# Layer norm, FSMN memory filter and ternary feed-forward with residual

A Trainium2 kernel in raw Bass, and a series of changes to it. Each change is traced through the code, then its result is given.

The kernel normalises 4,096 rows in eight chunks of 512, transposes each chunk on the Tensor engine, splits it into f32r high and low parts, projects it by `W1` into the filter layout `p`, and multiplies it by the ternarised weight. The padded taps pass through the DRAM tensor `taps_dram` into `runs`, from which GpSimd and Vector build banded matrices in four slots `T`; the Tensor engine applies these to `p` over three lags, and Scalar copies the sums into `y`. A last phase transposes `y` back, multiplies it by `W2` and adds the product to `x`, after GpSimd has added the feed-forward output, the constant rows and the edge correction. Each engine has one instruction queue; counting semaphores order every exchange between queues, and buffers indexed by `j`, `u` or `s` are reused after waits on their readers.

## The reference

~~~python
import numpy as np
import jax
import jax.numpy as jnp
def _softmax(x, axis=-1):
    return jax.nn.softmax(x, axis=axis)
def _gelu(x):
    return jax.nn.gelu(x, approximate=True)
def _silu(x):
    return jax.nn.silu(x)
def _sigmoid(x):
    return jax.nn.sigmoid(x)
def _layernorm(x, axis=-1, eps=1e-05):
    m = jnp.mean(x, axis=axis, keepdims=True)
    v = jnp.var(x, axis=axis, keepdims=True)
    return (x - m) / jnp.sqrt(v + eps)
def _scatter_add(tgt, idx, src, axis=0):
    return tgt.at[idx].add(src)
def _segment_sum(src, seg, n):
    return jax.ops.segment_sum(src, seg, n)
kernel_name = 'mk_prb_d1_jaxref_r4_a7c8ca'
def setup_inputs(seed: int=0):
    np.random.seed(seed)
    _w = jnp.asarray
    def _L0_attn_setup():
        import jax, jax.numpy as jnp
        import numpy as np
        B, T, D_IN, D_PROJ, D_OUT, MEM = (8, 512, 256, 256, 256, 40)
        def _fsmn_memory(p, memory_weights):
            M = memory_weights.shape[0] - 1
            b, t, d = p.shape
            rhs = memory_weights[1:][::-1].T[:, None, :]
            lhs = jnp.pad(p.transpose(0, 2, 1), ((0, 0), (0, 0), (M - 1, 0)))
            band = jax.lax.conv_general_dilated(lhs, rhs, window_strides=(1,), padding='VALID', feature_group_count=d, dimension_numbers=('NCH', 'OIH', 'NCH')).transpose(0, 2, 1)
            cs = jnp.cumsum(p, axis=1)
            band_sum = cs - jnp.pad(cs, ((0, 0), (M, 0), (0, 0)))[:, :t]
            total = cs[:, -1:]
            return band + memory_weights[0] * (total - band_sum)
        key = jax.random.key(seed)
        k1, k2, k3, k4 = jax.random.split(key, 4)
        x = jax.random.normal(k1, (B, T, D_IN), dtype=jnp.float32)
        lim1 = np.sqrt(6.0 / (D_IN + D_PROJ))
        lim2 = np.sqrt(6.0 / (D_PROJ + D_OUT))
        limm = np.sqrt(6.0 / (MEM + 1 + D_PROJ))
        W1 = jax.random.uniform(k2, (D_IN, D_PROJ), minval=-lim1, maxval=lim1, dtype=jnp.float32)
        W2 = jax.random.uniform(k3, (D_PROJ, D_OUT), minval=-lim2, maxval=lim2, dtype=jnp.float32)
        mw = jax.random.uniform(k4, (MEM + 1, D_PROJ), minval=-limm, maxval=limm, dtype=jnp.float32)
        mw = mw.at[0].set(0.0)
        bias1 = jnp.ones((D_PROJ,), dtype=jnp.float32)
        bias2 = jnp.ones((D_OUT,), dtype=jnp.float32)
        return {'input_data': x, 'W1': W1, 'bias1': bias1, 'W2': W2, 'bias2': bias2, 'memory_weights': mw}
    _L0_attn_in = _L0_attn_setup()
    def _L0_ffn_setup():
        import jax, jax.numpy as jnp
        import numpy as np
        THRESH_FACTOR = 0.7
        def ternary_quantize(w):
            delta = THRESH_FACTOR * jnp.mean(jnp.abs(w))
            return jnp.where(w > delta, 1.0, jnp.where(w < -delta, -1.0, 0.0)).astype(w.dtype)
        key = jax.random.key(seed)
        k1, k2, k3 = jax.random.split(key, 3)
        B, S, D_IN, D_OUT = (8, 1024, 256, 256)
        inp = {'input': jax.random.normal(k1, (B, S, D_IN), dtype=jnp.float32), 'weight': jax.random.normal(k2, (D_OUT, D_IN), dtype=jnp.float32) * (1.0 / np.sqrt(D_IN)), 'alpha': jnp.ones((1,), dtype=jnp.float32), 'bias': jax.random.normal(k3, (D_OUT,), dtype=jnp.float32) * (1.0 / np.sqrt(D_IN))}
        return inp
    _L0_ffn_in = _L0_ffn_setup()
    _d = {'L0_attn_input_data': _L0_attn_in['input_data'], 'L0_attn_W1': _L0_attn_in['W1'], 'L0_attn_bias1': _L0_attn_in['bias1'], 'L0_attn_W2': _L0_attn_in['W2'], 'L0_attn_bias2': _L0_attn_in['bias2'], 'L0_attn_memory_weights': _L0_attn_in['memory_weights'], 'L0_ffn_weight': _L0_ffn_in['weight'], 'L0_ffn_alpha': _L0_ffn_in['alpha'], 'L0_ffn_bias': _L0_ffn_in['bias']}
    _x0 = _d['L0_attn_input_data']
    _d['L0_attn_input_data'] = jax.random.normal(jax.random.fold_in(jax.random.key(seed), 1), (2, 2048, 256), dtype=_x0.dtype)
    del _x0
    return _d
def reference(L0_attn_input_data, L0_attn_W1, L0_attn_bias1, L0_attn_W2, L0_attn_bias2, L0_attn_memory_weights, L0_ffn_weight, L0_ffn_alpha, L0_ffn_bias):
    def _L0_attn_ref(input_data, W1, bias1, W2, bias2, memory_weights):
        import jax, jax.numpy as jnp
        import numpy as np
        B, T, D_IN, D_PROJ, D_OUT, MEM = (8, 512, 256, 256, 256, 40)
        def _fsmn_memory(p, memory_weights):
            M = memory_weights.shape[0] - 1
            b, t, d = p.shape
            rhs = memory_weights[1:][::-1].T[:, None, :]
            lhs = jnp.pad(p.transpose(0, 2, 1), ((0, 0), (0, 0), (M - 1, 0)))
            band = jax.lax.conv_general_dilated(lhs, rhs, window_strides=(1,), padding='VALID', feature_group_count=d, dimension_numbers=('NCH', 'OIH', 'NCH')).transpose(0, 2, 1)
            cs = jnp.cumsum(p, axis=1)
            band_sum = cs - jnp.pad(cs, ((0, 0), (M, 0), (0, 0)))[:, :t]
            total = cs[:, -1:]
            return band + memory_weights[0] * (total - band_sum)
        p = jnp.matmul(input_data, W1) + bias1
        p = _fsmn_memory(p, memory_weights)
        return jnp.matmul(p, W2) + bias2
    def _L0_ffn_ref(input, weight, alpha, bias):
        import jax, jax.numpy as jnp
        import numpy as np
        THRESH_FACTOR = 0.7
        def ternary_quantize(w):
            delta = THRESH_FACTOR * jnp.mean(jnp.abs(w))
            return jnp.where(w > delta, 1.0, jnp.where(w < -delta, -1.0, 0.0)).astype(w.dtype)
        w_ternary = ternary_quantize(weight)
        w_eff = w_ternary * alpha
        out = jnp.einsum('bsd,od->bso', input, w_eff) + bias
        return out
    x = L0_attn_input_data
    xn = _layernorm(x, axis=-1)
    x = x + _L0_attn_ref(xn, L0_attn_W1, L0_attn_bias1, L0_attn_W2, L0_attn_bias2, L0_attn_memory_weights) + _L0_ffn_ref(xn, L0_ffn_weight, L0_ffn_alpha, L0_ffn_bias)
    return x
_drawn_inputs = setup_inputs
def setup_inputs(seed=0):
    import zlib
    import numpy as np
    out = dict(_drawn_inputs(seed))
    spreads = {'L0_attn_bias1': (1.0, 0.6), 'L0_attn_bias2': (1.0, 0.6)}
    factors = {'L0_ffn_bias': 8.0}
    for name, (base, spread) in spreads.items():
        noise = np.random.default_rng([zlib.crc32(name.encode()), seed]).standard_normal(out[name].shape)
        drawn = base * np.exp(spread * noise) if base else spread * noise
        out[name] = jnp.asarray(drawn.astype(out[name].dtype))
    for name, factor in factors.items():
        out[name] = (out[name] * factor).astype(out[name].dtype)
    return out
~~~

## The kernel

This version passes the check below.

~~~python
import concourse.bass as bass
from concourse import mybir
from contextlib import ExitStack
def fsmn_ternary_layer(nc, x_in, W1_in, b1_in, W2_in, b2_in, mw_in, w_in, alpha_in, bias_in,
                       ident_in, tapsum_in, out):
    f32 = mybir.dt.float32
    f32r = mybir.dt.float32r
    ALU = mybir.AluOpType
    ACT = mybir.ActivationFunctionType
    AX = mybir.AxisListType
    B, S, D = x_in.shape
    TAPS = mw_in.shape[0] - 1
    P = 128
    KH = D // P
    TILES = B * S // P
    CH = 4
    N = CH * P
    CHUNKS = TILES // CH
    CPB = CHUNKS // B
    L = 32
    Q = P // L
    NB = S // L
    LAGS = (TAPS + L - 2) // L + 1
    LEAD = LAGS - 1
    G = KH * L
    GS = 4
    SLOTS = 4
    USES = G // GS // SLOTS
    EARLY = 2
    RUN = LAGS * L
    WROW = P
    assert L - 1 + RUN <= WROW
    C_TAPS, C_TAIL, C_SUM, C_MW0, C_B1, C_ALL = 0, TAPS, 2 * TAPS, 2 * TAPS + 1, 2 * TAPS + 2, 2 * TAPS + 3
    EPS = 1e-5
    THRESH = 0.7 / (D * D)
    x_dram = x_in.rearrange("b (t p) c -> p (b t) c", p=P)
    out_dram = out.rearrange("b (t p) c -> p (b t) c", p=P)
    taps_dram = nc.dram_tensor("padded_taps", [Q, G, WROW], f32, kind="Internal")
    ctx = ExitStack()
    with ctx:
        def sb(name, shape, dt=f32):
            return ctx.enter_context(nc.sbuf_tensor(name, shape, dt))
        def sem(name):
            return ctx.enter_context(nc.semaphore(name))
        x = sb("x", [P, TILES, D])
        p = sb("p", [P, G, B, LEAD + NB])
        runs = sb("runs", [P, G, RUN])
        T = [sb(f"T{s}", [P, GS, LAGS, Q, L]) for s in range(SLOTS)]
        y = sb("y", [P, G, B * NB])
        yT0 = p[:, 0:L, :, :].rearrange("p g b n -> p (g b n)")[:, 0:B * S]
        yT1 = [sb(f"yT1_{j}", [P, N]) for j in range(2)]
        xn = [sb(f"xn{j}", [P, CH, D]) for j in range(2)]
        hi = [[sb(f"hi{j}{h}", [P, N], f32r) for h in range(KH)] for j in range(2)]
        lo = [[sb(f"lo{j}{h}", [P, N], f32r) for h in range(KH)] for j in range(2)]
        ffn = [sb(f"ffn{u}", [P, 2 * D]) for u in range(2)]
        stats = [sb(f"stats{j}", [P, CH, 6]) for j in range(2)]
        meanvar = [sb(f"meanvar{j}", [P, CH, 2]) for j in range(2)]
        var = [sb(f"var{j}", [P, CH]) for j in range(2)]
        std = [sb(f"std{j}", [P, CH]) for j in range(2)]
        rinv = [sb(f"rinv{j}", [P, CH]) for j in range(2)]
        newt = [sb(f"newt{j}", [P, CH]) for j in range(2)]
        newt2 = [sb(f"newt2{j}", [P, CH]) for j in range(2)]
        rstd = [sb(f"rstd{j}", [P, CH]) for j in range(2)]
        shift = [sb(f"shift{j}", [P, CH]) for j in range(2)]
        ident = sb("ident", [P, P])
        ones = sb("ones", [P, P])
        tapsum = sb("tapsum", [TAPS + 2, C_ALL])
        mw = sb("mw", [TAPS + 2, D])
        W1 = sb("W1", [P, KH, D])
        W2 = sb("W2", [P, KH, D])
        W1h, W1l = sb("W1h", [P, KH, D], f32r), sb("W1l", [P, KH, D], f32r)
        W2h, W2l = sb("W2h", [P, KH, D], f32r), sb("W2l", [P, KH, D], f32r)
        w, tern = (ffn[u][:, :].rearrange("p (h d) -> p h d", h=KH) for u in range(2))
        wneg = yT1[0][:, :].rearrange("p (h d) -> p h d", h=KH)
        wabs = sb("wabs", [P, 1])
        warm = sb("warm", [P, 1])
        wT = sb("wT", [P, KH, D], f32r)
        delta = sb("delta", [P, 2])
        alpha = sb("alpha", [P, 1])
        biases = sb("biases", [P, 2, D])
        taps = sb("taps", [P, KH, C_ALL])
        wpad = sb("wpad", [P, KH, WROW])
        xsums = sb("xsums", [P, KH, CHUNKS])
        xsum = sb("xsum", [P, KH, B])
        total = sb("total", [P, KH, B])
        b1sum = sb("b1sum", [P, KH])
        const = sb("const", [P, KH, B])
        constT = sb("constT", [P, KH, B, P])
        tail = sb("tail", [P, KH, TAPS])
        biasrow = sb("biasrow", [P, D])
        rows = sb("rows", [P, B, D])
        edge = sb("edge", [TAPS, D])
        def bank(name):
            return ctx.enter_context(nc.psum_tensor(name, [P, N], f32))
        xT_ps = [bank(f"xT_ps{h}") for h in range(KH)]
        pT_ps = [bank(f"pT_ps{h}") for h in range(KH)]
        o_ps = [bank(f"o_ps{u}") for u in range(2)]
        y_ps = [bank(f"y_ps{u}") for u in range(2)]
        x_loaded = [sem(f"x_loaded{k}") for k in range(CHUNKS)]
        W1_loaded, ident_loaded, mw_loaded = sem("W1_loaded"), sem("ident_loaded"), sem("mw_loaded")
        w_loaded, W2_loaded, small_loaded = sem("w_loaded"), sem("W2_loaded"), sem("small_loaded")
        zeroed = sem("zeroed")
        taps_mm, taps_done, wpad_done, taps_stored = sem("taps_mm"), sem("taps_done"), sem("wpad_done"), sem("taps_stored")
        wabs_done, wsum_mm, delta_done, ndelta_done = sem("wabs_done"), sem("wsum_mm"), sem("delta_done"), sem("ndelta_done")
        wneg_done, tern_done, wT_mm, wT_done = sem("wneg_done"), sem("tern_done"), sem("wT_mm"), sem("wT_done")
        W1h_done, W1l_done, W2h_done, W2l_done = sem("W1h_done"), sem("W1l_done"), sem("W2h_done"), sem("W2l_done")
        runs_loaded = sem("runs_loaded")
        T_built = [sem(f"T_built{s}") for s in range(SLOTS)]
        stats_done, agg_done, var_done, std_done = sem("stats_done"), sem("agg_done"), sem("var_done"), sem("std_done")
        rinv_done, newt_done, newt2_done, rstd_done = sem("rinv_done"), sem("newt_done"), sem("newt2_done"), sem("rstd_done")
        shift_done, xn_done = sem("shift_done"), sem("xn_done")
        xT_mm = [sem(f"xT_mm{h}") for h in range(KH)]
        hi_done = [sem(f"hi_done{h}") for h in range(KH)]
        lo_done = [sem(f"lo_done{h}") for h in range(KH)]
        pT_mm = [sem(f"pT_mm{h}") for h in range(KH)]
        p_done = [sem(f"p_done{h}") for h in range(KH)]
        o_mm = [sem(f"o_mm{u}") for u in range(2)]
        o_taken = [sem(f"o_taken{u}") for u in range(2)]
        ffn_added = [sem(f"ffn_added{u}") for u in range(2)]
        xsum_done, total_mm, const_a, const_done = sem("xsum_done"), sem("total_mm"), sem("const_a"), sem("const_done")
        constT_done, tail_done, rows_mm, edge_mm = sem("constT_done"), sem("tail_done"), sem("rows_mm"), sem("edge_mm")
        biasrow_done, rows_done, edge_done, rows_added, edge_added = (
            sem("biasrow_done"), sem("rows_done"), sem("edge_done"), sem("rows_added"), sem("edge_added"))
        y_mm = [sem(f"y_mm{u}") for u in range(2)]
        y_done = [sem(f"y_done{u}") for u in range(2)]
        yT0_done, yT1_done = sem("yT0_done"), sem("yT1_done")
        yhi_done = [sem(f"yhi_done{h}") for h in range(KH)]
        ylo_done = [sem(f"ylo_done{h}") for h in range(KH)]
        out_done = [sem(f"out_done{u}") for u in range(2)]
        out_stored = sem("out_stored")
        ds = bass.ds
        chunk_tiles = lambda k, first=0, count=CH: ds(k * CH + first, count)
        block = ctx.enter_context(nc.Block())
        def build_T(engine, s, q, use):
            rows_q = slice(q * L, (q + 1) * L)
            engine.tensor_copy(T[s][rows_q, :, :, q, :],
                               runs[rows_q, ds(use * (SLOTS * GS) + s * GS, GS), :].rearrange("p g (l j) -> p g l j", j=L)
                               ).then_inc(T_built[s], 1)
        @block.sync
        def _(sp):
            def load_x(k):
                sp.dma_start(x[:, k * CH:(k + 1) * CH, :], x_dram[:, k * CH:(k + 1) * CH, :]).then_inc(x_loaded[k], 16)
            load_x(0)
            sp.dma_start(ident[:, :], ident_in).then_inc(ident_loaded, 16)
            sp.dma_start(W1[:, :, :], W1_in.rearrange("(h p) c -> p h c", p=P)).then_inc(W1_loaded, 16)
            load_x(1)
            sp.dma_start(w, w_in.rearrange("(h p) d -> p h d", p=P)).then_inc(w_loaded, 16)
            sp.dma_start(mw[0:TAPS + 1, :], mw_in).then_inc(mw_loaded, 16)
            sp.dma_start(mw[TAPS + 1:TAPS + 2, :], b1_in.rearrange("(a c) -> a c", a=1)).then_inc(mw_loaded, 16)
            sp.dma_start(tapsum[:, :], tapsum_in).then_inc(mw_loaded, 16)
            for k in range(2, CHUNKS // 2):
                load_x(k)
            sp.wait_ge(wpad_done, 1)
            for q in range(Q):
                sp.dma_start(taps_dram[q, :, :].rearrange("(h r) x -> r h x", h=KH),
                             wpad[q * L:(q + 1) * L, :, :]).then_inc(taps_stored, 16)
            for k in range(CHUNKS // 2, CHUNKS // 2 + 2):
                load_x(k)
            sp.wait_ge(taps_stored, 16 * Q)
            for q in range(Q):
                sp.dma_start(runs[q * L:(q + 1) * L, :, :],
                             bass.AP(tensor=taps_dram, offset=q * G * WROW, ap=[[1, L], [WROW, G], [1, RUN]])
                             ).then_inc(runs_loaded, 16)
            for k in range(CHUNKS // 2 + 2, CHUNKS):
                load_x(k)
            sp.dma_start(W2[:, :, :], W2_in.rearrange("(h p) c -> p h c", p=P)).then_inc(W2_loaded, 16)
            with sp.Fori(0, CHUNKS) as k:
                for u in range(2):
                    sp.wait_ge(out_done[u], k + 1)
                    sp.dma_start(out_dram[:, chunk_tiles(k, 2 * u, 2), :], x[:, chunk_tiles(k, 2 * u, 2), :]
                                 ).then_inc(out_stored, 16)
            sp.wait_ge(out_stored, 16 * 2 * CHUNKS)
        @block.gpsimd
        def _(pool):
            nc.gpsimd.memset(ones[:, :], 1.0).then_inc(zeroed, 1)
            nc.gpsimd.memset(wpad[:, :, :], 0.0).then_inc(zeroed, 1)
            for s in range(SLOTS):
                nc.gpsimd.memset(T[s][:, :, :, :, :], 0.0).then_inc(zeroed, 1)
            nc.gpsimd.memset(p[:, :, :, 0:LEAD], 0.0).then_inc(zeroed, 1)
            pool.dma_start(alpha[:, :], alpha_in.partition_broadcast(P)).then_inc(small_loaded, 16)
            pool.dma_start(biases[:, 0, :], b2_in.partition_broadcast(P)).then_inc(small_loaded, 16)
            pool.dma_start(biases[:, 1, :], bias_in.partition_broadcast(P)).then_inc(small_loaded, 16)
            pool.wait_ge(small_loaded, 16 * 3)
            nc.gpsimd.tensor_tensor(biasrow[:, :], biases[:, 0, :], biases[:, 1, :], ALU.add).then_inc(biasrow_done, 1)
            builds = [(s, q) for s in range(EARLY) for q in range(Q)]
            assert len(builds) <= 2 * (CHUNKS - 1)
            def first_builds(some):
                for s, q in some:
                    if q:
                        pool.wait_ge(T_built[s], q)
                    elif s:
                        pool.wait_ge(T_built[s - 1], Q)
                    build_T(nc.gpsimd, s, q, 0)
                if some:
                    s, q = some[-1]
                    pool.wait_ge(T_built[s], q + 1)
            for k in range(CHUNKS):
                if k == 1:
                    pool.wait_ge(runs_loaded, 16 * Q)
                    pool.wait_ge(zeroed, 3 + SLOTS)
                    pool.wait_ge(biasrow_done, 1)
                if k:
                    pool.wait_ge(ffn_added[1], k)
                    first_builds(builds[(k - 1) * 2:k * 2])
                for u in range(2):
                    pool.wait_ge(o_taken[u], k + 1)
                    at = x[:, chunk_tiles(k, 2 * u, 2), :]
                    nc.gpsimd.tensor_tensor(at, at, ffn[u][:, :].rearrange("p (t c) -> p t c", t=2),
                                            ALU.add).then_inc(ffn_added[u], 1)
            pool.wait_ge(ffn_added[1], CHUNKS)
            pool.wait_ge(rows_done, 1)
            for b in range(B):
                with pool.Fori(0, 2 * CPB) as k:
                    at = x[:, ds(k * 2 + b * (2 * 2 * CPB), 2), :]
                    pool.wait_ge(ffn_added[1], CHUNKS)
                    nc.gpsimd.tensor_tensor(at, at, rows[:, b:b + 1, :].to_broadcast([P, 2, D]),
                                            ALU.add).then_inc(rows_added, 1)
            pool.wait_ge(edge_done, 1)
            pool.wait_ge(rows_added, 2 * CHUNKS)
            for b in range(B):
                at = x[0:TAPS, b * CPB * CH, :]
                if b:
                    pool.wait_ge(edge_added, b)
                nc.gpsimd.tensor_tensor(at, at, edge[:, :], ALU.add).then_inc(edge_added, 1)
            pool.wait_ge(edge_added, B)
            def y_low(k, j):
                pool.wait_ge(yhi_done[0], k + 1)
                nc.gpsimd.tensor_tensor(lo[j][0][:, :], yT0[:, ds(k * N, N)], hi[j][0][:, :].bitcast(f32),
                                        ALU.subtract).then_inc(ylo_done[0], 1)
            with pool.Fori(0, CHUNKS // 2) as i:
                for j in range(2):
                    y_low(2 * i + j, j)
        @block.scalar
        def _(act):
            def root(k, j):
                act.wait_ge(var_done, k + 1)
                nc.scalar.activation(std[j][:, :], var[j][:, :], ACT.Sqrt).then_inc(std_done, 1)
            def normalise(k, j, reused):
                act.wait_ge(shift_done, k + 1)
                if reused:
                    act.wait_ge(xT_mm[KH - 1], k - 1)
                for t in range(CH):
                    last = nc.scalar.activation(xn[j][:, t, :], x[:, k * CH + t, :], ACT.Identity,
                                                bias=shift[j][:, t:t + 1], scale=rstd[j][:, t:t + 1])
                last.then_inc(xn_done, 1)
            def x_high(k, j, reused):
                for h in range(KH):
                    act.wait_ge(xT_mm[h], k + 1)
                    if reused and h == 0:
                        act.wait_ge(o_mm[1], k - 1)
                    nc.scalar.activation(hi[j][h][:, :], xT_ps[h][:, :], ACT.Copy,
                                         accum_out=xsums[:, h, ds(k, 1)]).then_inc(hi_done[h], 1)
            def take_ffn(k):
                for u in range(2):
                    act.wait_ge(o_mm[u], k + 1)
                    act.wait_ge(ffn_added[u], k)
                    nc.scalar.activation(ffn[u][:, :], o_ps[u][:, :], ACT.Copy,
                                         scale=alpha[:, 0:1]).then_inc(o_taken[u], 1)
            act.wait_ge(zeroed, 1)
            nc.scalar.activation(warm[:, :], ones[:, 0:1], ACT.Sqrt)
            root(0, 0)
            act.wait_ge(W1_loaded, 16)
            nc.scalar.activation(W1h[:, :, :], W1[:, :, :], ACT.Copy).then_inc(W1h_done, 1)
            normalise(0, 0, False)
            root(1, 1)
            act.wait_ge(w_loaded, 16)
            nc.scalar.activation(wneg, w, ACT.Abs, accum_out=wabs[:, 0:1]).then_inc(wabs_done, 1)
            x_high(0, 0, False)
            act.wait_ge(wT_mm, 1)
            nc.scalar.activation(wT[:, :, :], y_ps[1][:, :].rearrange("p (h o) -> p h o", h=KH),
                                 ACT.Copy).then_inc(wT_done, 1)
            act.wait_ge(small_loaded, 16 * 3)
            def first_phase(k, j, more=2):
                if more >= 1:
                    normalise(k + 1, 1 - j, True)
                if more >= 2:
                    root(k + 2, j)
                if more >= 1:
                    x_high(k + 1, 1 - j, True)
                take_ffn(k)
            for j in range(2):
                first_phase(j, j)
            with act.Fori(1, CHUNKS // 2 - 1) as i:
                for j in range(2):
                    first_phase(2 * i + j, j)
            first_phase(CHUNKS - 2, 0, more=1)
            first_phase(CHUNKS - 1, 1, more=0)
            act.wait_ge(W2_loaded, 16)
            nc.scalar.activation(W2h[:, :, :], W2[:, :, :], ACT.Copy).then_inc(W2h_done, 1)
            def take_y(i, s):
                act.wait_ge(y_mm[s % 2], i * (SLOTS // 2) + s // 2 + 1)
                nc.scalar.activation(y[:, ds(i * (SLOTS * GS) + s * GS, GS), :],
                                     y_ps[s % 2][:, :].rearrange("p (g n) -> p g n", g=GS),
                                     ACT.Copy).then_inc(y_done[s % 2], 1)
            with act.Fori(0, USES) as i:
                for s in range(SLOTS):
                    take_y(i, s)
            def y_high(k, j):
                act.wait_ge(o_mm[1], k + CHUNKS - 1)
                act.wait_ge(yT0_done, k + 1)
                nc.scalar.activation(hi[j][0][:, :], yT0[:, ds(k * N, N)], ACT.Copy).then_inc(yhi_done[0], 1)
                act.wait_ge(yT1_done, k + 1)
                nc.scalar.activation(hi[j][1][:, :], yT1[j][:, :], ACT.Copy).then_inc(yhi_done[1], 1)
            with act.Fori(0, CHUNKS // 2) as i:
                for j in range(2):
                    y_high(2 * i + j, j)
        @block.vector
        def _(dve):
            V = nc.vector
            def statistics(k, j):
                dve.wait_ge(x_loaded[k], 16)
                for t in range(CH):
                    last = V.bn_stats(stats[j][:, t, :], x[:, k * CH + t, :])
                last.then_inc(stats_done, 1)
                dve.wait_ge(stats_done, k + 1)
                for t in range(CH):
                    last = V.bn_aggr(meanvar[j][:, t, :], stats[j][:, t, :])
                last.then_inc(agg_done, 1)
                dve.wait_ge(agg_done, k + 1)
                V.tensor_scalar(var[j][:, :], meanvar[j][:, :, 1], EPS, None, ALU.add).then_inc(var_done, 1)
            def invert(k, j):
                dve.wait_ge(std_done, k + 1)
                V.reciprocal(rinv[j][:, :], std[j][:, :]).then_inc(rinv_done, 1)
            def newton_a(k, j):
                dve.wait_ge(rinv_done, k + 1)
                V.scalar_tensor_tensor(newt[j][:, :], rinv[j][:, :], -0.5, rinv[j][:, :],
                                       ALU.mult, ALU.mult).then_inc(newt_done, 1)
            def newton_b(k, j):
                dve.wait_ge(newt_done, k + 1)
                V.tensor_tensor(newt2[j][:, :], newt[j][:, :], var[j][:, :], ALU.mult).then_inc(newt2_done, 1)
            def newton_c(k, j):
                dve.wait_ge(newt2_done, k + 1)
                V.scalar_tensor_tensor(rstd[j][:, :], newt2[j][:, :], 1.5, rinv[j][:, :],
                                       ALU.add, ALU.mult).then_inc(rstd_done, 1)
            def shifts(k, j):
                dve.wait_ge(rstd_done, k + 1)
                V.scalar_tensor_tensor(shift[j][:, :], meanvar[j][:, :, 0], -1.0, rstd[j][:, :],
                                       ALU.mult, ALU.mult).then_inc(shift_done, 1)
            def x_low(k, j, h):
                dve.wait_ge(hi_done[h], k + 1)
                V.tensor_tensor(lo[j][h][:, :], xT_ps[h][:, :], hi[j][h][:, :].bitcast(f32),
                                ALU.subtract).then_inc(lo_done[h], 1)
            def to_filter_layout(k, h):
                dve.wait_ge(pT_mm[h], k + 1)
                dst = p[:, h * L:(h + 1) * L, ds(k // CPB, 1), ds((k % CPB) * (N // L) + LEAD, N // L)]
                V.transpose(dst.rearrange("p r b n -> p (b n) r"),
                            pT_ps[h][:, :].rearrange("p (n i) -> p n i", i=L)[:, :, ::-1]).then_inc(p_done[h], 1)
            statistics(0, 0)
            invert(0, 0)
            newton_a(0, 0)
            newton_b(0, 0)
            newton_c(0, 0)
            shifts(0, 0)
            statistics(1, 1)
            dve.wait_ge(W1h_done, 1)
            V.tensor_tensor(W1l[:, :, :], W1[:, :, :], W1h[:, :, :].bitcast(f32), ALU.subtract).then_inc(W1l_done, 1)
            invert(1, 1)
            newton_a(1, 1)
            dve.wait_ge(zeroed, 2)
            dve.wait_ge(taps_mm, 1)
            V.tensor_copy(wpad[:, :, L - 1:L - 1 + TAPS],
                          y_ps[0][:, 0:KH * C_ALL].rearrange("p (h c) -> p h c", h=KH)[:, :, 0:TAPS]).then_inc(wpad_done, 1)
            V.tensor_copy(taps[:, :, :], y_ps[0][:, 0:KH * C_ALL].rearrange("p (h c) -> p h c", h=KH)).then_inc(taps_done, 1)
            newton_b(1, 1)
            newton_c(1, 1)
            shifts(1, 1)
            x_low(0, 0, 0)
            x_low(0, 0, 1)
            dve.wait_ge(wsum_mm, 1)
            V.tensor_scalar(delta[:, 0:1], y_ps[1][:, 0:1], THRESH, None, ALU.mult).then_inc(delta_done, 1)
            V.tensor_scalar(delta[:, 1:2], y_ps[1][:, 0:1], -THRESH, None, ALU.mult).then_inc(ndelta_done, 1)
            dve.wait_ge(ndelta_done, 1)
            V.tensor_scalar(wneg, w, delta[:, 1:2], None, ALU.is_lt).then_inc(wneg_done, 1)
            dve.wait_ge(wneg_done, 1)
            V.scalar_tensor_tensor(tern, w, delta[:, 0:1], wneg, ALU.is_gt, ALU.subtract).then_inc(tern_done, 1)
            def first_phase(k, j, more=2):
                if more >= 2:
                    statistics(k + 2, j)
                to_filter_layout(k, 0)
                if more >= 2:
                    invert(k + 2, j)
                to_filter_layout(k, 1)
                if more >= 2:
                    newton_a(k + 2, j)
                if more >= 1:
                    x_low(k + 1, 1 - j, 0)
                if more >= 2:
                    newton_b(k + 2, j)
                if more >= 1:
                    x_low(k + 1, 1 - j, 1)
                if more >= 2:
                    newton_c(k + 2, j)
                    shifts(k + 2, j)
            for k in range(CHUNKS - 2):
                first_phase(k, k % 2)
            first_phase(CHUNKS - 2, 0, more=1)
            V.tensor_reduce(xsum[:, :, :], xsums[:, :, :].rearrange("p h (b k) -> p h b k", b=B),
                            axis=AX.X, op=ALU.add).then_inc(xsum_done, 1)
            first_phase(CHUNKS - 1, 1, more=0)
            V.tensor_tensor(b1sum[:, :], taps[:, :, C_B1], taps[:, :, C_SUM], ALU.mult).then_inc(const_a, 1)
            for h in range(KH):
                last = V.tensor_scalar(tail[:, h, :], taps[:, h, C_TAIL:C_TAIL + TAPS], taps[:, h, C_B1:C_B1 + 1], None, ALU.mult)
            last.then_inc(tail_done, 1)
            dve.wait_ge(total_mm, 1)
            for h in range(KH):
                V.scalar_tensor_tensor(total[:, h, :], taps[:, h, C_B1:C_B1 + 1].to_broadcast([P, B]), float(S),
                                       xT_ps[0][:, B * h:B * h + B], ALU.mult, ALU.add).then_inc(const_a, 1)
            dve.wait_ge(const_a, 1 + KH)
            for h in range(KH):
                V.tensor_scalar(const[:, h, :], total[:, h, :], taps[:, h, C_MW0:C_MW0 + 1], b1sum[:, h:h + 1],
                                ALU.mult, ALU.add).then_inc(const_done, 1)
            dve.wait_ge(const_done, KH)
            V.tensor_copy(constT[:, :, :, :], const[:, :, :].unsqueeze(3).to_broadcast([P, KH, B, P])).then_inc(constT_done, 1)
            dve.wait_ge(rows_mm, 1)
            dve.wait_ge(biasrow_done, 1)
            for b in range(B):
                last = V.tensor_tensor(rows[:, b, :], xT_ps[1][:, b * D:(b + 1) * D], biasrow[:, :], ALU.add)
            last.then_inc(rows_done, 1)
            dve.wait_ge(edge_mm, 1)
            V.tensor_copy(edge[:, :], pT_ps[0][0:TAPS, 0:D]).then_inc(edge_done, 1)
            def from_filter_layout(dst, k, h):
                src = y[:, h * L:(h + 1) * L, ds(k * (N // L), N // L)].rearrange("p r n -> p n r")
                return V.transpose(dst.rearrange("p (n i) -> p n i", i=L), src)
            dve.wait_ge(runs_loaded, 16 * Q)
            dve.wait_ge(zeroed, 3 + SLOTS)
            for s in range(EARLY, SLOTS):
                for q in range(Q):
                    build_T(V, s, q, 0)
            def rebuild_slot(i, s):
                dve.wait_ge(y_mm[s % 2], (i - 1) * (SLOTS // 2) + s // 2 + 1)
                for q in range(Q):
                    build_T(V, s, q, i)
            assert USES // KH + 1 == USES - 1
            with dve.Fori(1, USES - 1) as i:
                for s in range(SLOTS):
                    rebuild_slot(i, s)
            dve.wait_ge(W2h_done, 1)
            V.tensor_tensor(W2l[:, :, :], W2[:, :, :], W2h[:, :, :].bitcast(f32), ALU.subtract).then_inc(W2l_done, 1)
            for u in range(2):
                dve.wait_ge(y_done[u], G // GS // KH // 2)
            for s in range(SLOTS):
                rebuild_slot(USES - 1, s)
                for k in range(s * CHUNKS // SLOTS, (s + 1) * CHUNKS // SLOTS):
                    from_filter_layout(yT0[:, ds(k * N, N)], k, 0).then_inc(yT0_done, 1)
            for u in range(2):
                dve.wait_ge(y_done[u], G // GS // 2)
            def y_second_half(k, j):
                from_filter_layout(yT1[j][:, :], k, 1).then_inc(yT1_done, 1)
                dve.wait_ge(yhi_done[1], k + 1)
                V.tensor_tensor(lo[j][1][:, :], yT1[j][:, :], hi[j][1][:, :].bitcast(f32),
                                ALU.subtract).then_inc(ylo_done[1], 1)
            def finish(k):
                for u in range(2):
                    dve.wait_ge(o_mm[u], k + CHUNKS + 1)
                    at = x[:, chunk_tiles(k, 2 * u, 2), :]
                    V.tensor_tensor(at, o_ps[u][:, :].rearrange("p (t c) -> p t c", t=2), at,
                                    ALU.add).then_inc(out_done[u], 1)
            y_second_half(0, 0)
            dve.wait_ge(rows_added, 2 * CHUNKS)
            dve.wait_ge(edge_added, B)
            for k in range(CHUNKS):
                if k + 1 < CHUNKS:
                    y_second_half(k + 1, (k + 1) % 2)
                finish(k)
        @block.tensor
        def _(pe):
            mm = nc.tensor.matmul
            def transposes(k, j):
                pe.wait_ge(xn_done, k + 1)
                for h in range(KH):
                    pe.wait_ge(lo_done[h], k)
                    for t in range(CH):
                        last = nc.tensor.transpose(xT_ps[h][:, t * P:(t + 1) * P], xn[j][:, t, h * P:(h + 1) * P], ident[:, :])
                    last.then_inc(xT_mm[h], 1)
            def project(k, j):
                for h in range(KH):
                    pe.wait_ge(p_done[h], k)
                    hs = slice(h * P, (h + 1) * P)
                    for d in range(KH):
                        if h == 0:
                            pe.wait_ge(hi_done[d], k + 1)
                        mm(pT_ps[h][:, :], W1h[:, d, hs], hi[j][d][:, :], start=(d == 0), stop=False)
                        mm(pT_ps[h][:, :], W1l[:, d, hs], hi[j][d][:, :], start=False, stop=False)
                    for d in range(KH):
                        if h == 0:
                            pe.wait_ge(lo_done[d], k + 1)
                        last = mm(pT_ps[h][:, :], W1h[:, d, hs], lo[j][d][:, :], start=False, stop=(d == KH - 1))
                    last.then_inc(pT_mm[h], 1)
            def feed_forward(k, j):
                for u in range(2):
                    pe.wait_ge(o_taken[u], k)
                    for t in range(2):
                        cols = slice((2 * u + t) * P, (2 * u + t + 1) * P)
                        for d in range(KH):
                            mm(o_ps[u][:, t * D:(t + 1) * D], hi[j][d][:, cols], wT[:, d, :], start=(d == 0), stop=False)
                            last = mm(o_ps[u][:, t * D:(t + 1) * D], lo[j][d][:, cols], wT[:, d, :],
                                      start=False, stop=(d == KH - 1))
                    last.then_inc(o_mm[u], 1)
            pe.wait_ge(ident_loaded, 16)
            transposes(0, 0)
            pe.wait_ge(zeroed, 1)
            pe.wait_ge(wabs_done, 1)
            mm(y_ps[1][:, 0:1], ones[:, :], wabs[:, :], start=True, stop=True).then_inc(wsum_mm, 1)
            pe.wait_ge(mw_loaded, 16 * 3)
            for h in range(KH):
                last = mm(y_ps[0][:, h * C_ALL:(h + 1) * C_ALL], mw[:, h * P:(h + 1) * P], tapsum[:, :], start=True, stop=True)
            last.then_inc(taps_mm, 1)
            pe.wait_ge(W1l_done, 1)
            pe.wait_ge(W1h_done, 1)
            def first_phase(k, j, more=True):
                project(k, j)
                if more:
                    transposes(k + 1, 1 - j)
                feed_forward(k, j)
            project(0, 0)
            pe.wait_ge(tern_done, 1)
            for d in range(KH):
                for o in range(KH):
                    last = nc.tensor.transpose(y_ps[1][:, d * D + o * P:d * D + (o + 1) * P], tern[:, o, d * P:(d + 1) * P], ident[:, :])
            last.then_inc(wT_mm, 1)
            transposes(1, 1)
            pe.wait_ge(wT_done, 1)
            feed_forward(0, 0)
            first_phase(1, 1)
            with pe.Fori(1, CHUNKS // 2 - 1) as i:
                for j in range(2):
                    first_phase(2 * i + j, j)
            first_phase(CHUNKS - 2, 0)
            first_phase(CHUNKS - 1, 1, more=False)
            pe.wait_ge(xsum_done, 1)
            for h in range(KH):
                for d in range(KH):
                    last = mm(xT_ps[0][:, B * h:B * h + B], W1[:, d, h * P:(h + 1) * P], xsum[:, d, :],
                              start=(d == 0), stop=(d == KH - 1))
            last.then_inc(total_mm, 1)
            def filter_slot(i, s):
                pe.wait_ge(T_built[s], Q * (i + 1))
                pe.wait_ge(y_done[s % 2], i * (SLOTS // 2) + s // 2)
                for g in range(GS):
                    for lag in range(LAGS):
                        moving = p[:, ds(i * (SLOTS * GS) + s * GS + g, 1), :, LEAD - lag:LEAD - lag + NB]
                        last = mm(y_ps[s % 2][:, g * B * NB:(g + 1) * B * NB], T[s][:, g, lag, :, :].rearrange("p q j -> p (q j)"),
                                  moving.rearrange("p g b n -> p (g b) n"), start=(lag == 0), stop=(lag == LAGS - 1))
                last.then_inc(y_mm[s % 2], 1)
            for h in range(KH):
                pe.wait_ge(p_done[h], CHUNKS)
            pe.wait_ge(zeroed, 3 + SLOTS)
            filter_slot(0, 0)
            pe.wait_ge(W2_loaded, 16)
            pe.wait_ge(constT_done, 1)
            pe.wait_ge(tail_done, 1)
            for b in range(B):
                for h in range(KH):
                    last = mm(xT_ps[1][:, b * D:(b + 1) * D], constT[:, h, b, :], W2[:, h, :], start=(h == 0), stop=(h == KH - 1))
            last.then_inc(rows_mm, 1)
            for h in range(KH):
                last = mm(pT_ps[0][0:TAPS, 0:D], tail[:, h, :], W2[:, h, :], start=(h == 0), stop=(h == KH - 1))
            last.then_inc(edge_mm, 1)
            for s in range(1, SLOTS):
                filter_slot(0, s)
            with pe.Fori(1, USES) as i:
                for s in range(SLOTS):
                    filter_slot(i, s)
            pe.wait_ge(W2l_done, 1)
            for u in range(2):
                pe.wait_ge(o_taken[u], CHUNKS)
            def output(k, j):
                for h in range(KH):
                    pe.wait_ge(yhi_done[h], k + 1)
                    pe.wait_ge(ylo_done[h], k + 1)
                for u in range(2):
                    pe.wait_ge(out_done[u], k)
                    for t in range(2):
                        cols = slice((2 * u + t) * P, (2 * u + t + 1) * P)
                        dst = o_ps[u][:, t * D:(t + 1) * D]
                        for h in range(KH):
                            mm(dst, hi[j][h][:, cols], W2h[:, h, :], start=(h == 0), stop=False)
                            mm(dst, hi[j][h][:, cols], W2l[:, h, :], start=False, stop=False)
                            last = mm(dst, lo[j][h][:, cols], W2h[:, h, :], start=False, stop=(h == KH - 1))
                    last.then_inc(o_mm[u], 1)
            for j in range(2):
                output(j, j)
            with pe.Fori(1, CHUNKS // 2) as i:
                for j in range(2):
                    output(2 * i + j, j)
_INS = ["L0_attn_input_data", "L0_attn_W1", "L0_attn_bias1", "L0_attn_W2", "L0_attn_bias2",
        "L0_attn_memory_weights", "L0_ffn_weight", "L0_ffn_alpha", "L0_ffn_bias"]
def _constants(taps):
    import numpy as np
    m = np.zeros((taps + 2, 2 * taps + 3), np.float32)
    for d in range(taps):
        m[1 + d, d] = 1
        m[0, d] = -1
        m[1 + d, taps:taps + d] = -1
        m[0, taps + d] = taps - 1 - d
    m[1:taps + 1, 2 * taps] = 1
    m[0, 2 * taps] = -taps
    m[0, 2 * taps + 1] = 1
    m[taps + 1, 2 * taps + 2] = 1
    return {"ident": np.eye(128, dtype=np.float32), "tapsum": m}
def kernel(**inputs):
    import numpy as np
    import concourse.bacc as bacc
    from concourse.bass_utils import run_bass_kernel_spmd
    nc = bacc.Bacc("TRN2", target_bir_lowering=False, num_devices=1)
    arrays, args = {}, []
    consts = _constants(inputs["L0_attn_memory_weights"].shape[0] - 1)
    for name, a in [(n, inputs[n]) for n in _INS] + list(consts.items()):
        a = np.ascontiguousarray(a)
        arrays[f"in_{name}_dram"] = a
        args.append(nc.dram_tensor(f"in_{name}_dram", a.shape, mybir.dt.from_np(a.dtype), kind="ExternalInput").ap())
    shape = inputs["L0_attn_input_data"].shape
    args.append(nc.dram_tensor("out_dram", shape, mybir.dt.float32, kind="ExternalOutput").ap())
    fsmn_ternary_layer(nc, *args)
    r = run_bass_kernel_spmd(nc, [arrays], core_ids=[0])
    return r.results[0]["out_dram"]
~~~

## The check

Each version is built for the chip and then run in the instruction-level simulator with its race detector on. The run must end, and the outputs must be finite and agree with the reference within bounds. A version can fail by a data race (a PSUM bank conflict among them), a semaphore race, a deadlock, NaN or inf, wrong values, a read of memory that it has not written, or a refusal by the build. The simulator fills memory that was never written with NaN and refuses most reads of bytes that still belong to an earlier tile.

## Change 1, to the kernel above

~~~diff
--- before.py
+++ after.py
@@ -373,6 +373,15 @@
             V.tensor_scalar(wneg, w, delta[:, 1:2], None, ALU.is_lt).then_inc(wneg_done, 1)
             dve.wait_ge(wneg_done, 1)
             V.scalar_tensor_tensor(tern, w, delta[:, 0:1], wneg, ALU.is_gt, ALU.subtract).then_inc(tern_done, 1)
+            x_low(0, 0, 0)
+            x_low(0, 0, 1)
+            invert(1, 1)
+            newton_a(1, 1)
+            newton_b(1, 1)
+            newton_c(1, 1)
+            shifts(1, 1)
+            dve.wait_ge(W2h_done, 1)
+            V.tensor_tensor(W2l[:, :, :], W2[:, :, :], W2h[:, :, :].bitcast(f32), ALU.subtract).then_inc(W2l_done, 1)
             def first_phase(k, j, more=2):
                 if more >= 2:
                     statistics(k + 2, j)
@@ -421,11 +430,6 @@
             def from_filter_layout(dst, k, h):
                 src = y[:, h * L:(h + 1) * L, ds(k * (N // L), N // L)].rearrange("p r n -> p n r")
                 return V.transpose(dst.rearrange("p (n i) -> p n i", i=L), src)
-            dve.wait_ge(runs_loaded, 16 * Q)
-            dve.wait_ge(zeroed, 3 + SLOTS)
-            for s in range(EARLY, SLOTS):
-                for q in range(Q):
-                    build_T(V, s, q, 0)
             def rebuild_slot(i, s):
                 dve.wait_ge(y_mm[s % 2], (i - 1) * (SLOTS // 2) + s // 2 + 1)
                 for q in range(Q):
~~~

The change adds, after `tern` on the Vector queue, further calls of `x_low`, `invert`, the Newton steps and `shifts`, plus a `W2l` subtract, and removes the builds of slots `EARLY` to `SLOTS - 1`. Two things are to be checked: whether `W2h_done` can be reached before the Vector queue runs `first_phase`, and whether every `T_built[s]` reaches the count that `filter_slot(0, s)` waits for.

`W2h_done` is incremented once, by the Scalar queue after its last `first_phase`. That queue's `root(2, 0)` waits for `var_done` at 3, and the third increment comes from `statistics(k + 2, j)` in the Vector queue's `first_phase(0, 0)`, now behind the `W2h_done` wait. That is a circle.

`filter_slot(0, s)` waits for `T_built[s]` at 4. GpSimd builds slots 0 and 1; `T_built[2]` stays at 0, because `rebuild_slot(1, 2)` waits for `y_mm[0]` at 2, which needs `filter_slot(0, 2)`. That is a second circle.

Both lie behind the repeated `x_low(0, 0, 0)`. It rewrites `lo[0][0]` after waiting only for `hi_done[0]` at 1, long satisfied. The first `x_low` released `project(0, 0)`, whose matmuls into `pT_ps[0]` and `pT_ps[1]` both read `lo[0][0]`. The Vector queue has waited for `taps_mm` and `wsum_mm`, signalled by matmuls issued before `project(0, 0)`, so neither covers those reads. The rewrite races with them, and it is met before either circle.

Verdict: it fails with a data race.

Result: the version failed with a data race.

~~~text
RaceCondition: Single-core race (core 0)
WRITE(lo00) without proper synchronization with prior op READ(lo00) which is PE instruction #22, but this WRITE is only synchronized with PE instructions through #11.
Prior Instruction I-1135 :  PE Matmult out=[dt.float32@pT_ps1_set:[[512, 128], [1, 512]]] in=[dt.float32r@lo00_set:[[512, 128], [1, 512]], dt.float32r@W1h_set+128:[[512, 128], [1, 128]]] start_tensor_calc=False stop_tensor_calc=False tile_size=(128, 128) tile_position=(0, 0) 
Current Instruction I-641 : DVE TensorTensor wait:S[hi_done0]>=1 out=[dt.float32r@lo00_set:[[512, 128], [1, 512]]] in=[dt.float32@xT_ps0_set:[[512, 128], [1, 512]], dt.float32@hi00_set:[[512, 128], [1, 512]]] op=AluOpType.subtract  update:S[lo_done0]++1
~~~

## Change 2, to the kernel above

~~~diff
--- before.py
+++ after.py
@@ -201,13 +201,14 @@
                     pool.wait_ge(biasrow_done, 1)
                 if k:
                     pool.wait_ge(ffn_added[1], k)
-                    first_builds(builds[(k - 1) * 2:k * 2])
+                    first_builds(builds[(k - 1) * 3:k * 3])
                 for u in range(2):
                     pool.wait_ge(o_taken[u], k + 1)
                     at = x[:, chunk_tiles(k, 2 * u, 2), :]
                     nc.gpsimd.tensor_tensor(at, at, ffn[u][:, :].rearrange("p (t c) -> p t c", t=2),
                                             ALU.add).then_inc(ffn_added[u], 1)
             pool.wait_ge(ffn_added[1], CHUNKS)
+            assert len(builds) <= 3 * (CHUNKS - 1)
             pool.wait_ge(rows_done, 1)
             for b in range(B):
                 with pool.Fori(0, 2 * CPB) as k:
~~~

The change makes the GpSimd queue issue its first `T` builds three per chunk instead of two and adds an assertion on their number. Two things are to be checked: whether the new slices of `builds` cover every pair of `s` and `q` exactly once and in order, and whether the `T_built` waits in `first_builds` still order each build after the one before it across the new group boundaries.

`builds` holds `EARLY` times `Q`, that is 2 × 4 = 8 pairs, with `s` outermost. The slice `builds[(k - 1) * 3:k * 3]` gives entries 0 to 2 at `k` = 1, 3 to 5 at `k` = 2, 6 and 7 at `k` = 3, and nothing for `k` = 4 to 7. Each pair appears once and in order, and the new assertion compares 8 with 21. `T_built[0]` and `T_built[1]` each reach the 4 that `filter_slot(0, 0)` and `filter_slot(0, 1)` need.

Group one ends with (0, 2) and waits for `T_built[0]` at 3. Group two opens with (0, 3), which waits for 3 again; (1, 0) waits for `T_built[0]` at 4, (1, 1) waits for `T_built[1]` at 1, and the group closes on 2. Group three waits for 2, then 3, and closes on 4. An empty group skips `some[-1]`. The waits for `runs_loaded` at 64 and `zeroed` at 7 still stand at `k == 1`, before the first build, so every build reads landed data and follows its memset.

Verdict: it passes the check.

Result: the version passed the check.

## Change 3, to the kernel above

~~~diff
--- before.py
+++ after.py
@@ -269,6 +269,15 @@
             act.wait_ge(wT_mm, 1)
             nc.scalar.activation(wT[:, :, :], y_ps[1][:, :].rearrange("p (h o) -> p h o", h=KH),
                                  ACT.Copy).then_inc(wT_done, 1)
+            act.wait_ge(wpad_done, 1)
+            for q in range(Q):
+                act.dma_start(taps_dram[q, :, :].rearrange("(h r) x -> r h x", h=KH),
+                              wpad[q * L:(q + 1) * L, :, :]).then_inc(taps_stored, 16)
+            act.wait_ge(taps_stored, 16 * Q)
+            for q in range(Q):
+                act.dma_start(runs[q * L:(q + 1) * L, :, :],
+                              bass.AP(tensor=taps_dram, offset=q * G * WROW, ap=[[1, L], [WROW, G], [1, RUN]])
+                              ).then_inc(runs_loaded, 16)
             act.wait_ge(small_loaded, 16 * 3)
             def first_phase(k, j, more=2):
                 if more >= 1:
@@ -278,9 +287,7 @@
                 if more >= 1:
                     x_high(k + 1, 1 - j, True)
                 take_ffn(k)
-            for j in range(2):
-                first_phase(j, j)
-            with act.Fori(1, CHUNKS // 2 - 1) as i:
+            with act.Fori(0, CHUNKS // 2 - 1) as i:
                 for j in range(2):
                     first_phase(2 * i + j, j)
             first_phase(CHUNKS - 2, 0, more=1)
~~~

The change adds stores to `taps_dram` and loads of `runs` on the Scalar queue beside those on the Sync queue, and folds the two peeled `first_phase` calls into the loop. Two things are to be checked: whether `16 * Q` on `taps_stored` and on `runs_loaded` means all the data awaited has landed, and whether the loop from 0 issues the same waits and buffers as the peeled calls.

Each queue now issues four stores to `taps_dram` and four loads of `runs`, so `taps_stored` and `runs_loaded` each end at 128 while every wait asks for 64. The Sync queue's loads read `taps_dram` once `taps_stored` is 64, which its own four stores supply. The Scalar stores rewrite the same four blocks behind `act.wait_ge(wpad_done, 1)`, a count that precedes all Sync stores and loads. No wait there covers `runs_loaded`, so the write of `taps_dram` races with the Sync reads of it.

The rewritten bytes equal the old ones, because `wpad` is unchanged. Another fault could give wrong values on a chip: two landed loads from each queue make `runs_loaded` 64 with the `q` = 2 and 3 rows missing. It comes later on the Scalar queue, after the stores.

The loop from 0 makes three trips, `k` = 0 to 5. At `k` = 0 and 1 it calls `first_phase` with the same `k`, `j` and `more` as the peeled calls, so waits and buffers match. That place holds.

Verdict: it fails with a data race.

Result: the version failed with a data race.

~~~text
RaceCondition: Single-core race (core 0)
WRITE(padded_taps) without proper synchronization with prior op READ(padded_taps) that updates runs_loaded to 16, but this WRITE only waited on runs_loaded >= 0. Both are SDMA packets (numbered per (queue, engine) ring, over the whole run, in the order their producers registered them): prior is packets on HWDGE queue of SP (qSPDynamicHW) engines 0,1,2,3,4,5,6,7,8,9,10,11,12,13,14,15 (#16 on engine 0); current is packets on HWDGE queue of Activation (qActDynamicHW) engines 0,1,2,3,4,5,6,7,8,9,10,11,12,13,14,15 (#0 on engine 0): different DMA queues, and nothing but a waited semaphore orders pac [cut]
[cut]
~~~

## Change 4, to the kernel above

~~~diff
--- before.py
+++ after.py
@@ -546,7 +546,6 @@
                 pe.wait_ge(p_done[h], CHUNKS)
             pe.wait_ge(zeroed, 3 + SLOTS)
             filter_slot(0, 0)
-            pe.wait_ge(W2_loaded, 16)
             pe.wait_ge(constT_done, 1)
             pe.wait_ge(tail_done, 1)
             for b in range(B):
~~~

The change removes the Tensor queue's wait on `W2_loaded` ahead of the matmuls that form the rows and the edge. Two things are to be checked: whether the waits left before those matmuls, such as `constT_done` and `tail_done`, imply that the load of `W2` has landed, and whether `W2l_done` still orders the reads of `W2h` and `W2l` in `output` after that load.

The matmuls into `xT_ps[1]` read `constT` and `W2`. `constT_done` comes from the Vector queue and is computed from `taps`, `b1sum` and `total`; `total` rests on `total_mm`, whose matmuls read `W1` and `xsum`. `tail_done` rests on `taps` alone. Before them, `filter_slot(0, 0)` waits for `T_built[0]`, which follows `runs_loaded`, and `p_done[h]` at 8 reaches back to the `x_loaded` counts. The load of `W2` is a separate Sync transfer that signals `W2_loaded`, and it is issued after all of those loads. The Trainium skill's page "DMA: Bandwidth & Descriptors" gives the completion semaphore as the ordering between a transfer and its user. The first row matmul can therefore read `W2` while the load is still writing it.

For `output`, Scalar waits for `W2_loaded` at 16 before it writes `W2h`; Vector waits for `W2h_done` before it writes `W2l`; the Tensor queue waits for `W2l_done`. That chain holds, but its Tensor wait stands after the row and edge matmuls, so it leaves their reads of `W2` racing with the load.

Verdict: it fails with a data race.

Result: the version failed with a data race.

~~~text
RaceCondition: Single-core race (core 0)
READ(W2) without proper synchronization with prior op WRITE(W2) that updates W2_loaded to 16, but this READ only waited on W2_loaded >= 0. The prior op is SDMA packets on HWDGE queue of SP (qSPDynamicHW) engines 0,1,2,3,4,5,6,7,8,9,10,11,12,13,14,15 (#22 on engine 0).
Prior Instruction I-76 :  SP DMACopy out=[dt.float32@W2_set:[[512, 128], [256, 2], [1, 256]]] in=[dt.float32@in_L0_attn_W2_dram_set:[[256, 128], [32768, 2], [1, 256]]] queue=qSPDynamicHW mode=Copy oob_is_err=True cce_op=AluOpType.bypass single_packet=False ant_dge_precooked=True  update:S[W2_loaded]+=16
[cut]
~~~
